# Starting credits for six cross-engine semaphores, with the matching waits re-based, in the raw-block similarity and upsampling kernel

A Trainium2 kernel in raw Bass, reviewed for correctness before it was run.

## The reference

~~~python
import numpy as np
import jax
import jax.numpy as jnp
def _softmax(x, axis=-1):
    return jax.nn.softmax(x, axis=axis)
def _gelu(x):
    return jax.nn.gelu(x, approximate=True)
def _silu(x):
    return jax.nn.silu(x)
def _sigmoid(x):
    return jax.nn.sigmoid(x)
def _layernorm(x, axis=-1, eps=1e-5):
    m = jnp.mean(x, axis=axis, keepdims=True)
    v = jnp.var(x, axis=axis, keepdims=True)
    return (x - m) / jnp.sqrt(v + eps)
def _scatter_add(tgt, idx, src, axis=0):
    return tgt.at[idx].add(src)
def _segment_sum(src, seg, n):
    return jax.ops.segment_sum(src, seg, n)
kernel_name = 'mk_conv_seq_d1_conv_nchw16_fcec8b'
def setup_inputs(seed: int = 0):
    np.random.seed(seed)
    _w = jnp.asarray
    def _rec_inputs():
        import jax
        import jax.numpy as jnp
        _gk = jax.random.key(seed)
        x = -0.003879 + 1.002 * jax.random.normal(jax.random.fold_in(_gk, 1), (1, 16, 88, 88), jnp.float32)
        return x
    x = _rec_inputs()
    def _L0_conv_setup():
        import jax, jax.numpy as jnp
        import numpy as np
        NMEM, NSEQ, C, WF, HF = (30, 16, 256, 22, 22)
        WL, HL = (88, 88)
        ALPHA = 20.0
        def _bilinear(x, size):
            return jax.image.resize(x, x.shape[:-2] + tuple(size), method='bilinear', antialias=False)
        key = jax.random.key(seed)
        k1, k2, k3, k4 = jax.random.split(key, 4)
        return {'test_scores': jax.random.normal(k1, (1, NSEQ, WL, HL), jnp.float32), 'train_labels': jax.random.uniform(k2, (NMEM, NSEQ, WL, HL), jnp.float32), 'test_feat': jax.random.normal(k3, (1, NSEQ, C, WF, HF), jnp.float32), 'train_feats': jax.random.normal(k4, (NMEM, NSEQ, C, WF, HF), jnp.float32), 'softmax_temp': jnp.full((1,), 50.0, jnp.float32)}
    _L0_conv_all = _L0_conv_setup()
    _L0_conv_in = {k: v for k, v in _L0_conv_all.items() if k in ('train_labels', 'test_feat', 'train_feats', 'softmax_temp', )}
    del _L0_conv_all
    return {
        "x": x,
        "L0_conv_train_labels": _L0_conv_in["train_labels"],
        "L0_conv_test_feat": _L0_conv_in["test_feat"],
        "L0_conv_train_feats": _L0_conv_in["train_feats"],
        "L0_conv_softmax_temp": _L0_conv_in["softmax_temp"],
    }
def reference(x, L0_conv_train_labels, L0_conv_test_feat, L0_conv_train_feats, L0_conv_softmax_temp):
    import jax
    import jax.numpy as jnp
    def _L0_conv_ref(test_scores, train_labels, test_feat, train_feats, softmax_temp):
        import jax, jax.numpy as jnp
        import numpy as np
        NMEM, NSEQ, C, WF, HF = (30, 16, 256, 22, 22)
        WL, HL = (88, 88)
        ALPHA = 20.0
        def _bilinear(x, size):
            return jax.image.resize(x, x.shape[:-2] + tuple(size), method='bilinear', antialias=False)
        nmem, nseq, c, wf, hf = train_feats.shape
        _, _, wl, hl = test_scores.shape
        p2 = wf * hf
        tr = jnp.transpose(train_feats, (1, 2, 0, 3, 4)).reshape(nseq, c, nmem * p2)
        te = jnp.transpose(test_feat, (1, 2, 0, 3, 4)).reshape(nseq, c, p2)
        tr = tr / jnp.sqrt(jnp.einsum('bij,bij->bj', tr, tr))[:, None, :]
        te = te / jnp.sqrt(jnp.einsum('bij,bij->bj', te, te))[:, None, :]
        sim = jnp.einsum('bij,bik->bjk', te, tr)
        sim = sim.reshape(nseq, p2, nmem, p2).transpose(2, 0, 1, 3)
        labels_down = _bilinear(train_labels, (wf, hf)).reshape(nmem, nseq, p2)
        p = jax.nn.softmax(softmax_temp * sim, axis=3)
        pmt_down = jnp.einsum('mnij,mnj->mni', p, labels_down).reshape(nmem, nseq, wf, hf)
        pmt = _bilinear(pmt_down, (wl, hl))
        mean = jnp.mean(pmt, axis=0, keepdims=True)
        std = jnp.std(pmt, axis=0, ddof=1, keepdims=True)
        certainty = jnp.exp(ALPHA / (1.0 + std ** 2) - ALPHA)
        return certainty * mean + test_scores
    def _gn(v, G=8, eps=1e-5):
        B_, C_, H_, W_ = v.shape
        g = v.reshape(B_, G, C_ // G, H_, W_)
        m = jnp.mean(g, axis=(2, 3, 4), keepdims=True)
        s = jnp.var(g, axis=(2, 3, 4), keepdims=True)
        return ((g - m) / jnp.sqrt(s + eps)).reshape(v.shape)
    def _ln_c(v, eps=1e-6):
        m = jnp.mean(v, axis=1, keepdims=True)
        s = jnp.var(v, axis=1, keepdims=True)
        return (v - m) / jnp.sqrt(s + eps)
    def _ln_t(v, eps=1e-5):
        m = jnp.mean(v, axis=-1, keepdims=True)
        s = jnp.var(v, axis=-1, keepdims=True)
        return (v - m) / jnp.sqrt(s + eps)
    def _to_tokens(v):
        B_, C_, H_, W_ = v.shape
        return v.reshape(B_, C_, H_ * W_).transpose(0, 2, 1)
    def _from_tokens(t, like):
        B_, C_, H_, W_ = like.shape
        return t.transpose(0, 2, 1).reshape(B_, C_, H_, W_)
    x = _L0_conv_ref(x, L0_conv_train_labels, L0_conv_test_feat, L0_conv_train_feats, L0_conv_softmax_temp)
    return x
_drawn_inputs = setup_inputs
def setup_inputs(seed=0):
    import zlib
    import numpy as np
    out = dict(_drawn_inputs(seed))
    spreads = {}
    factors = {'L0_conv_train_labels': 6.938, 'L0_conv_test_feat': 6.713, 'L0_conv_train_feats': 6.945}
    for name, (base, spread) in spreads.items():
        noise = np.random.default_rng([zlib.crc32(name.encode()), seed]).standard_normal(out[name].shape)
        drawn = base * np.exp(spread * noise) if base else spread * noise
        out[name] = jnp.asarray(drawn.astype(out[name].dtype))
    for name, factor in factors.items():
        out[name] = (out[name] * factor).astype(out[name].dtype)
    return out
~~~

## The kernel before

This version passed the check below.

~~~python
from contextlib import ExitStack
import concourse.bass as bass
from concourse import mybir
ALU = mybir.AluOpType
ACT = mybir.ActivationFunctionType
AX = mybir.AxisListType
F32 = mybir.dt.float32
F32R = mybir.dt.float32r
I32 = mybir.dt.int32
BF16 = mybir.dt.bfloat16
P = 128
NMEM, NSEQ, C, WF, HF = 30, 16, 256, 22, 22
WL, HL = 88, 88
PIX = WF * HF
CC = C // P
KT = 4
KP = PIX // KT
ZC = 32
U = 6
BODIES = NMEM // U
PAIRS = NMEM * NSEQ
NCOL = PAIRS + NSEQ
AHEAD = U - 1
ROWS = NMEM // 2
WIN = 5
WP = WIN * WF
WINDOWS = [4 * w for w in range(5)] + [HF - WIN]
IMG = 120
BATCHES = NMEM * NSEQ // IMG
UPS = 4
VAR = 16 + 2
ALPHA = 20.0
STEPS = 3
RSQ = 3 + 3 * STEPS
MAGIC = 0x5F3759DF
def upsampling():
    import numpy as np
    def line(n_in, n_out):
        w = np.zeros((n_in, n_out), np.float32)
        for o in range(n_out):
            at = (o + 0.5) * n_in / n_out - 0.5
            lo = int(np.floor(at))
            for i, f in ((lo, 1 - (at - lo)), (lo + 1, at - lo)):
                w[min(max(i, 0), n_in - 1), o] += f
        return w
    rows = line(WF, WL)
    up = np.zeros((WIN, WF, VAR, WL), np.float32)
    for k in range(16):
        v, f = k // UPS, (k % UPS + 0.5) / UPS
        up[v, :, k] = (1 - f) * rows
        up[v + 1, :, k] = f * rows
    up[0, :, 16] = rows
    up[WIN - 1, :, 17] = rows
    return up.reshape(WP, VAR * WL)
def selector():
    import numpy as np
    s = np.zeros((KT, ZC // 2, 2, 2, ZC // 2), np.float32)
    for r in range(ZC // 2):
        for d in range(2):
            s[:, r, d, d, r] = 1.0
    return s.reshape(P, ZC)
def build(nc, x, labels, test_feat, train_feats, temp, c_ident, c_sel, c_up, out):
    with ExitStack() as ctx:
        def sb(name, shape, dt=F32):
            return ctx.enter_context(nc.sbuf_tensor(name, shape, dt))
        def ps(name, shape):
            return ctx.enter_context(nc.psum_tensor(name, shape, F32))
        def sem(name):
            return ctx.enter_context(nc.semaphore(name))
        raw_all = sb("raw_all", [P, U, CC, PIX])
        raw = [raw_all[:, s] for s in range(U)]
        hi = [sb(f"hi{s}", [P, CC, PIX], F32R) for s in range(U)]
        lo = [sb(f"lo{s}", [P, CC, PIX], F32R) for s in range(U)]
        sq = [sb(f"sq{s}", [P, CC, PIX]) for s in range(2)]
        sumsq = [sb(f"sumsq{s}", [P, KT, P]) for s in range(2)]
        norms = sb("norms", [P, 2 * KT, 32])
        seed = sb("seed", [P, 2 * KT])
        root_a = sb("root_a", [P, 2 * KT])
        root_b = sb("root_b", [P, 2 * KT])
        rk = [sb(f"rk{s}", [P, 2 * KT]) for s in range(U // 2)]
        prob = [sb(f"prob{s}", [KP, KT, PIX]) for s in range(2)]
        lab = sb("lab", [KP, NMEM * NSEQ, KT])
        z_all = sb("z_all", [KP, ROWS * 258])
        z = [sb(f"z{s}", [KP, KT * ZC]) for s in range(2)]
        z_zero = sb("z_zero", [KP, ZC])
        te_raw = sb("te_raw", [P, CC, PIX])
        te_sq = sb("te_sq", [P, CC, PIX])
        te_ss = sb("te_ss", [P, PIX])
        te_r = sb("te_r", [P, PIX])
        te_a = sb("te_a", [P, PIX])
        te_b = sb("te_b", [P, PIX])
        te_hi = sb("te_hi", [P, CC, PIX], F32R)
        te_lo = sb("te_lo", [P, CC, PIX], F32R)
        sums = [sb(f"sums{g}", [P, PIX]) for g in range(2)]
        rden = sb("rden", [WP, 6, 2, ROWS])
        down = sb("down", [WP, 6, NSEQ * NMEM + NSEQ])
        ident = sb("ident", [P, P])
        ones = sb("ones", [P, P])
        sel = sb("sel", [P, ZC])
        tempc = sb("tempc", [P, 1])
        s_bank = [ps(f"s_bank{b}", [P, 512]) for b in range(KT)]
        n_bank = ps("n_bank", [P, 512])
        pv_bank = [ps(f"pv_bank{g}", [P, 512]) for g in range(2)]
        m_bank = ps("m_bank", [P, 512])
        const_in = sem("const_in")
        lab_in = sem("lab_in")
        te_in = sem("te_in")
        tr_in = [sem(f"tr_in{s}") for s in range(U)]
        x_in = sem("x_in")
        inited = sem("inited")
        lab_sum = sem("lab_sum")
        lab_turned = sem("lab_turned")
        lab_kept = sem("lab_kept")
        squared = sem("squared")
        rounded = sem("rounded")
        rest = sem("rest")
        added = sem("added")
        normed = sem("normed")
        root = sem("root")
        scored = sem("scored")
        exped = sem("exped")
        z_ready = sem("z_ready")
        z_built = sem("z_built")
        weighed = sem("weighed")
        kept = sem("kept")
        gathered = sem("gathered")
        divided = sem("divided")
        te_squared = sem("te_squared")
        te_added = sem("te_added")
        te_summed = sem("te_summed")
        te_root = sem("te_root")
        te_scaled = sem("te_scaled")
        te_rounded = sem("te_rounded")
        te_ready = sem("te_ready")
        centred = sem("centred")
        upped = sem("upped")
        up_squared = sem("up_squared")
        up_read = sem("up_read")
        up_reduced = sem("up_reduced")
        tail = sem("tail")
        tail_exp = sem("tail_exp")
        out_done = sem("out_done")
        tr_v = train_feats.rearrange("m n (p c) h w -> m n p c (h w)", c=CC)
        te_v = test_feat.rearrange("o n (p c) h w -> (o n) p c (h w)", c=CC)
        lab_v = labels.rearrange("m n (y r) x -> (m n) y r x", r=UPS)
        flat = raw_all[:, :, :, :].rearrange("p u c k -> p (u c k)")
        lab_raw = flat[0:IMG, 0:WF * 2 * HL].rearrange("p (y r x) -> p y r x", r=2, x=HL)
        lab_rows = sb("lab_rows", [IMG, WF, HF, 2])
        lab_down = sb("lab_down", [IMG, PIX])
        up32 = flat[0:WP, 0:VAR * WL].rearrange("p (v y) -> p v y", v=VAR)
        at = VAR * WL
        xin, mean, var = (
            flat[0:WL, at + NSEQ * HL * b:at + NSEQ * HL * (b + 1)].rearrange("p (n x) -> p n x", x=HL)
            for b in range(3)
        )
        up = sb("up", [WP, VAR, WL], F32R)
        down_hi = sb("down_hi", [WP, 6, NSEQ * NMEM + NSEQ], F32R)
        down_lo = sb("down_lo", [WP, 6, NSEQ * NMEM + NSEQ], F32R)
        up_sq = [prob[b][0:WL, 0, 0:NSEQ * NMEM] for b in range(2)]
        xm = sb("xm", [WL, NSEQ * HL])
        zeros = sb("zeros", [P, 512], BF16)
        bias = sb("bias", [P, 1])
        z_rows = z_all[:, :].rearrange("p (r x) -> p r x", r=ROWS)
        z_labels = z_rows[:, :, 0:256:ZC].rearrange("p r (b t) -> p r b t", b=2)
        centring = sem("centring")
        def tiles_of(ap):
            return ap.rearrange("p (t k) -> p t k", t=KT)
        def flat_of(ap):
            return ap.rearrange("p n x -> p (n x)")
        def lab_of(n):
            return lab[:, :, :].rearrange("p (r b n) t -> p r b n t", b=2, n=NSEQ)[:, :, :, n, :]
        def down_at(n):
            return down[:, :, bass.ds(n * NMEM, NMEM)].rearrange("p w (g r) -> p w g r", g=2)
        block = ctx.enter_context(nc.Block())
        @block.sync
        def _(sp):
            sp.dma_start(ident[:, :], c_ident).then_inc(const_in, 16)
            sp.dma_start(sel[:, :], c_sel).then_inc(const_in, 16)
            sp.dma_start(tempc[:, :], temp.rearrange("(o t) -> o t", o=1).broadcast_to((P, 1))).then_inc(const_in, 16)
            sp.dma_start(te_raw[:, :, :], te_v[0]).then_inc(te_in, 16)
            for b in range(BATCHES):
                if b:
                    sp.wait_ge(lab_sum, 2 * b)
                sp.dma_start(lab_raw, lab_v[b * IMG:(b + 1) * IMG, :, 1:3, :]).then_inc(lab_in, 16)
            sp.wait_ge(lab_sum, 2 * BATCHES)
            for u in range(U):
                sp.dma_start(raw[u], tr_v[u, 0]).then_inc(tr_in[u], 16)
            def refill(q, m, n, u):
                sp.wait_ge(squared, q - U + 1)
                sp.wait_ge(rounded, q - U + 1)
                sp.wait_ge(rest, q - U + 1)
                sp.dma_start(raw[u], tr_v[m, n]).then_inc(tr_in[u], 16)
            def bodies(n, i0):
                with sp.Fori(i0, BODIES) as i:
                    for u in range(U):
                        refill(n * NMEM + i * U + u, i * U + u, n, u)
            bodies(0, 1)
            with sp.Fori(1, NSEQ) as n:
                sp.wait_ge(te_scaled, n * CC)
                sp.dma_start(te_raw[:, :, :], te_v[n]).then_inc(te_in, 16)
                bodies(n, 0)
            for u in range(AHEAD):
                refill(PAIRS + u, u, 0, u)
            sp.wait_ge(squared, PAIRS + AHEAD)
            sp.wait_ge(rounded, PAIRS + AHEAD)
            sp.wait_ge(rest, PAIRS + AHEAD)
            sp.dma_start(up32, c_up.rearrange("p (v y) -> p v y", v=VAR)).then_inc(x_in, 16)
            sp.dma_start(xin, x.rearrange("o n y x -> y (o n) x")).then_inc(x_in, 16)
            sp.wait_ge(tail, 4)
            sp.dma_start(out.rearrange("o n y x -> y (o n) x"), var).then_inc(out_done, 16)
            sp.wait_ge(out_done, 16)
        @block.scalar
        def _(act):
            act.sem_inc(exped, KT)
            def prepare(q, s, loads, late=True):
                act.wait_ge(tr_in[s], loads * 16)
                if late or q >= 2:
                    act.wait_ge(added, q - 1)
                act.activation(sq[s % 2][:, :, :], raw[s], ACT.Square).then_inc(squared, 1)
                if late:
                    act.wait_ge(scored, (q - U + 1) * KT)
                act.copy(hi[s][:, :, :], raw[s]).then_inc(rounded, 1)
            def exps(q, duo, u, tiles):
                if 0 in tiles:
                    act.wait_ge(root, (duo + 1) * RSQ)
                    act.wait_ge(weighed, q + 1)
                for t in tiles:
                    act.wait_ge(scored, q * KT + t + 1)
                    act.activation(prob[u % 2][:, t, :], s_bank[t][0:KP, 0:PIX], ACT.Exp,
                                   scale=rk[u // 2][0:KP, (u % 2) * KT + t:(u % 2) * KT + t + 1]).then_inc(exped, 1)
            for q in range(AHEAD):
                prepare(q, q, 1, late=False)
            with act.Fori(0, NSEQ) as n:
                act.wait_ge(te_in, n * 16 + 16)
                act.wait_ge(te_ready, n)
                act.activation(te_sq[:, :, :], te_raw[:, :, :], ACT.Square).then_inc(te_squared, 1)
                act.wait_ge(te_scaled, n * CC + CC)
                act.wait_ge(scored, n * (NMEM * KT))
                act.copy(te_hi[:, :, :], te_sq[:, :, :]).then_inc(te_rounded, 1)
                with act.Fori(0, BODIES) as i:
                    for u in range(U):
                        q = n * NMEM + i * U + u
                        duo = n * (NMEM // 2) + i * (U // 2) + u // 2
                        exps(q, duo, u, (0, 1))
                        prepare(q + AHEAD, (u + AHEAD) % U, n * BODIES + i + ((u + AHEAD) // U + 1))
                        exps(q, duo, u, (2, 3))
            def read_up(j, x):
                act.wait_ge(upped, j + 1)
                if not (isinstance(j, int) and j < 2):
                    act.wait_ge(up_reduced, j - 1)
                k = x if isinstance(x, int) else (x[1])
                at = x if isinstance(x, int) else x[0]
                act.activation(up_sq[k % 2], s_bank[k % 4][0:WL, 0:PAIRS], ACT.Square).then_inc(up_squared, 1)
                act.copy(mean[:, :, at], s_bank[k % 4][0:WL, PAIRS:PAIRS + NSEQ]).then_inc(up_read, 1)
            act.wait_ge(x_in, 32)
            act.copy(up[:, :, :], up32).then_inc(centred, 1)
            act.sem_inc(up_read, 4)
            act.wait_ge(weighed, PAIRS + 2)
            for j in (0, 1):
                read_up(j, j)
            with act.Fori(0, 5) as w:
                for k in range(16):
                    j = w * 16 + (2 + k)
                    read_up(j, (j, 2 + k))
            for j in range(82, WL):
                read_up(j, j)
            act.wait_ge(tail, 2)
            act.activation(xm[:, :], xm[:, :], ACT.Exp, scale=ALPHA, bias=bias[0:WL, 0:1]).then_inc(tail_exp, 1)
        @block.gpsimd
        def _(pool):
            pool.memset(ones[:, :], 1.0).then_inc(inited, 1)
            pool.memset(z_all[:, :], 0.0).then_inc(inited, 1)
            pool.memset(zeros[:, :], 0.0).then_inc(inited, 1)
            pool.memset(bias[:, :], -ALPHA).then_inc(inited, 1)
            for s in range(2):
                pool.memset(sumsq[s][:, :, :], 1.0).then_inc(inited, 1)
            pool.wait_ge(inited, 2)
            pool.memset(z_rows[:, :, 1:257:ZC], 1.0).then_inc(inited, 1)
            with pool.Fori(0, NSEQ) as n:
                with pool.Fori(0, BODIES) as i:
                    pool.wait_ge(z_built, n + 1)
                    for u in range(U):
                        pool.wait_ge(weighed, n * NMEM + i * U + (u + 1))
                        pool.tensor_copy(z[u % 2][:, :], z_all[:, bass.ds((i * U + u) * (KT * ZC), KT * ZC)]).then_inc(z_ready, 1)
        @block.vector
        def _(dve):
            def newton(r, a, b, square, out, s, base):
                bits = r.bitcast(I32)
                dve.tensor_scalar(bits, square.bitcast(I32), 1, None, ALU.arith_shift_right).then_inc(s, 1)
                dve.wait_ge(s, base + 1)
                dve.tensor_scalar(bits, bits, -1.0, float(MAGIC), ALU.mult, ALU.add).then_inc(s, 1)
                for k in range(STEPS):
                    at = base + 2 + 3 * k
                    dve.wait_ge(s, at)
                    dve.tensor_tensor(a, r, r, ALU.mult).then_inc(s, 1)
                    dve.wait_ge(s, at + 1)
                    dve.scalar_tensor_tensor(out=b, in0=a, scalar=-0.5, in1=square, op0=ALU.mult, op1=ALU.mult).then_inc(s, 1)
                    dve.wait_ge(s, at + 2)
                    dve.scalar_tensor_tensor(out=out if k == STEPS - 1 else r, in0=b, scalar=1.5, in1=r,
                                             op0=ALU.add, op1=ALU.mult).then_inc(s, 1)
            def prepare(q, s, late=True):
                dve.wait_ge(squared, q + 1)
                if late or q >= 2:
                    dve.wait_ge(normed, q - 1)
                dve.tensor_tensor(sumsq[s % 2][:, :, 0:KP], tiles_of(sq[s % 2][:, 0, :]), tiles_of(sq[s % 2][:, 1, :]),
                                  ALU.add).then_inc(added, 1)
                dve.wait_ge(rounded, q + 1)
                dve.tensor_tensor(lo[s][:, :, :], raw[s], hi[s][:, :, :].bitcast(F32), ALU.subtract).then_inc(rest, 1)
            def roots(duo, s, late=True):
                dve.wait_ge(normed, duo * 2 + 2)
                dve.transpose(norms[:, :, :].rearrange("p a b -> p (a b)"), n_bank[:, 0:2 * P]).then_inc(root, 1)
                dve.wait_ge(root, duo * RSQ + 1)
                if late:
                    dve.wait_ge(exped, (duo - U // 2) * (2 * KT) + (2 * KT + KT))
                newton(seed[:, :], root_a[:, :], root_b[:, :], norms[:, :, 0], rk[s][:, :], root, duo * RSQ + 1)
            for b in range(BATCHES):
                dve.wait_ge(lab_in, 16 * b + 16)
                mid = lab_raw.rearrange("p y r (x q) -> p y r x q", q=UPS)
                dve.tensor_tensor(lab_rows[:, :, :, :], mid[:, :, 0, :, 1:3], mid[:, :, 1, :, 1:3], ALU.add).then_inc(lab_sum, 1)
                dve.wait_ge(lab_sum, 2 * b + 1)
                if b:
                    dve.wait_ge(lab_turned, KT * b)
                dve.tensor_tensor(lab_down[:, :].rearrange("p (y x) -> p y x", y=WF), lab_rows[:, :, :, 0], lab_rows[:, :, :, 1],
                                  ALU.add).then_inc(lab_sum, 1)
                for t in range(KT):
                    dve.wait_ge(lab_turned, KT * b + t + 1)
                    dve.tensor_scalar(lab[:, b * IMG:(b + 1) * IMG, t], s_bank[t][0:KP, 0:IMG], 0.25, None,
                                      ALU.mult).then_inc(lab_kept, 1)
            dve.wait_ge(inited, 7)
            dve.wait_ge(const_in, 48)
            for q in range(AHEAD):
                prepare(q, q, late=False)
                if q % 2:
                    roots(q // 2, q // 2, late=False)
            dve.wait_ge(lab_kept, BATCHES * KT)
            with dve.Fori(0, NSEQ) as n:
                dve.wait_ge(z_ready, n * NMEM)
                dve.tensor_copy(z_labels, lab_of(n)).then_inc(z_built, 1)
                dve.wait_ge(te_squared, n + 1)
                dve.tensor_tensor(te_ss[:, :], te_sq[:, 0, :], te_sq[:, 1, :], ALU.add).then_inc(te_added, 1)
                dve.wait_ge(te_summed, n + 1)
                newton(te_r[:, :], te_a[:, :], te_b[:, :], m_bank[:, 0:PIX], te_r[:, :], te_root, n * (RSQ - 1))
                dve.wait_ge(te_root, n * (RSQ - 1) + (RSQ - 1))
                for c in range(CC):
                    dve.scalar_tensor_tensor(out=te_sq[:, c, :].rearrange("p (x y) -> p x y", x=HF),
                                             in0=te_raw[:, c, :].rearrange("p (y x) -> p x y", y=WF),
                                             scalar=tempc[:, 0:1],
                                             in1=te_r[:, :].rearrange("p (y x) -> p x y", y=WF),
                                             op0=ALU.mult, op1=ALU.mult).then_inc(te_scaled, 1)
                dve.wait_ge(te_rounded, n + 1)
                dve.tensor_tensor(te_lo[:, :, :], te_sq[:, :, :], te_hi[:, :, :].bitcast(F32), ALU.subtract).then_inc(te_ready, 1)
                with dve.Fori(0, BODIES) as i:
                    for u in range(U):
                        v = u + AHEAD
                        prepare(n * NMEM + i * U + v, v % U)
                        if v % 2:
                            roots(n * (NMEM // 2) + i * (U // 2) + v // 2, v % U // 2)
                dve.wait_ge(weighed, n * NMEM + (NMEM + 2))
                dve.wait_ge(gathered, n)
                for g in range(2):
                    dve.tensor_copy(sums[g][:, :], pv_bank[g][:, 0:PIX]).then_inc(kept, 1)
                dve.wait_ge(gathered, n + 1)
                quot = m_bank[0:WP, 0:12 * ZC].rearrange("p (w g d r) -> p w g d r", w=6, g=2, d=2)
                dve.reciprocal(rden[:, :, :, :], quot[:, :, :, 1, 0:ROWS]).then_inc(divided, 1)
                dve.wait_ge(divided, n * 2 + 1)
                dve.tensor_tensor(down_at(n), quot[:, :, :, 0, 0:ROWS], rden[:, :, :, :], ALU.mult).then_inc(divided, 1)
            dve.wait_ge(divided, 2 * NSEQ)
            down4 = down[:, :, 0:PAIRS].rearrange("p w (n m) -> p w n m", m=NMEM)
            for w in range(6):
                dve.tensor_reduce(down[:, w, PAIRS:], down4[:, w], AX.X, ALU.add).then_inc(centring, 1)
            dve.wait_ge(centring, 6)
            dve.tensor_scalar(down[:, :, PAIRS:], down[:, :, PAIRS:], 1.0 / NMEM, None, ALU.mult).then_inc(centring, 1)
            dve.wait_ge(centring, 7)
            for w in range(6):
                dve.tensor_tensor(down4[:, w], down4[:, w],
                                  down[:, w, PAIRS:].rearrange("p (n o) -> p n o", o=1).broadcast_to((WP, NSEQ, NMEM)), ALU.subtract).then_inc(centring, 1)
            dve.wait_ge(centring, 13)
            dve.tensor_copy(down_hi[:, :, :], down[:, :, :]).then_inc(centring, 1)
            dve.wait_ge(centring, 14)
            dve.tensor_tensor(down_lo[:, :, :], down[:, :, :], down_hi[:, :, :].bitcast(F32), ALU.subtract).then_inc(centring, 1)
            def reduce(j, k, x):
                dve.wait_ge(up_squared, j + 1)
                dve.tensor_reduce(var[:, :, x], up_sq[k % 2].rearrange("p (n m) -> p n m", m=NMEM), AX.X,
                                  ALU.add).then_inc(up_reduced, 1)
            for j in (0, 1):
                reduce(j, j, j)
            with dve.Fori(0, 5) as w:
                for k in range(16):
                    reduce(w * 16 + (2 + k), 2 + k, w * 16 + (2 + k))
            for j in range(82, WL):
                reduce(j, j, j)
            dve.wait_ge(up_reduced, WL)
            dve.tensor_scalar(xm[:, :], flat_of(var), 1.0 / (NMEM - 1), 1.0, ALU.mult, ALU.add).then_inc(tail, 1)
            dve.wait_ge(tail, 1)
            dve.reciprocal(xm[:, :], xm[:, :]).then_inc(tail, 1)
            dve.wait_ge(tail_exp, 1)
            dve.wait_ge(up_read, WL + 4)
            dve.tensor_tensor(xm[:, :], xm[:, :], flat_of(mean), ALU.mult).then_inc(tail, 1)
            dve.wait_ge(tail, 3)
            dve.tensor_tensor(flat_of(var), xm[:, :], flat_of(xin), ALU.add).then_inc(tail, 1)
        @block.tensor
        def _(pe):
            pe.sem_inc(weighed, 2)
            def norm(q, s, duo):
                pe.wait_ge(added, q + 1)
                if s % 2 == 0 and not (isinstance(duo, int) and duo == 0):
                    pe.wait_ge(root, (duo - 1) * RSQ + 1)
                at = s % 2 * P
                for g in range(4):
                    mm = pe.matmul(n_bank[32 * g:32 * g + 32, at:at + P], ones[:, 0:32], sumsq[s % 2][:, :, 32 * g:32 * g + 32],
                                   start=True, stop=True)
                mm.then_inc(normed, 1)
            def scores(q, s, t):
                if t == 0:
                    pe.wait_ge(rest, q + 1)
                pe.wait_ge(exped, q * KT + (t + 1))
                for k, (part, c, te) in enumerate([(hi, 0, te_hi), (hi, 0, te_lo), (hi, 1, te_hi), (hi, 1, te_lo),
                                                   (lo, 0, te_hi), (lo, 1, te_hi)]):
                    mm = pe.matmul(s_bank[t][0:KP, 0:PIX], part[s][:, c, t * KP:(t + 1) * KP], te[:, c, :],
                                   start=(k == 0), stop=(k == 5))
                mm.then_inc(scored, 1)
            def weigh(q, u):
                pe.wait_ge(z_ready, q + 1)
                pe.wait_ge(exped, q * KT + 2 * KT)
                for t in range(KT):
                    mm = pe.matmul(pv_bank[u % 2][32 * t:32 * t + 32, 0:PIX], z[u % 2][:, t * ZC:(t + 1) * ZC], prob[u % 2][:, t, :],
                                   start=False, stop=False, skip_group_check=True)
                mm.then_inc(weighed, 1)
            pe.wait_ge(const_in, 48)
            for b in range(BATCHES):
                pe.wait_ge(lab_sum, 2 * b + 2)
                for t in range(KT):
                    if b:
                        pe.wait_ge(lab_kept, KT * (b - 1) + t + 1)
                    pe.transpose(s_bank[t][0:KP, 0:IMG], lab_down[:, t * KP:(t + 1) * KP], ident[0:IMG, 0:IMG]).then_inc(lab_turned, 1)
            pe.wait_ge(lab_kept, BATCHES * KT)
            pe.wait_ge(inited, 7)
            for q in range(AHEAD):
                norm(q, q, q // 2)
            with pe.Fori(0, NSEQ) as n:
                pe.wait_ge(kept, n * 2)
                for g in range(2):
                    for t in range(KT):
                        pe.matmul(pv_bank[g][32 * t:32 * t + 32, 0:PIX], zeros[0:KP, 0:32], zeros[0:KP, 0:PIX],
                                  start=True, stop=False, skip_group_check=True)
                pe.wait_ge(te_added, n + 1)
                pe.wait_ge(divided, n * 2)
                pe.matmul(m_bank[:, 0:PIX], ones[:, :], te_ss[:, :], start=True, stop=True).then_inc(te_summed, 1)
                with pe.Fori(0, BODIES) as i:
                    pe.wait_ge(te_ready, n + 1)
                    for u in range(U):
                        q = n * NMEM + i * U + u
                        scores(q, u, 0)
                        scores(q, u, 1)
                        if u:
                            weigh(n * NMEM + i * U + (u - 1), u - 1)
                        scores(q, u, 2)
                        scores(q, u, 3)
                        v = u + AHEAD
                        norm(n * NMEM + i * U + v, v % U, n * (NMEM // 2) + i * (U // 2) + v // 2)
                    weigh(n * NMEM + i * U + (U - 1), U - 1)
                pe.wait_ge(kept, n * 2 + 2)
                for w in range(6):
                    for g in range(2):
                        at = (2 * w + g) * ZC
                        mm = pe.matmul(m_bank[0:WP, at:at + ZC], sums[g][:, WINDOWS[w] * WF:WINDOWS[w] * WF + WP], sel[:, :],
                                       start=True, stop=True)
                mm.then_inc(gathered, 1)
            def upsample(j, b, k, hi_w, lo_w):
                pe.wait_ge(up_read, j + 1)
                pe.matmul(s_bank[b][0:WL, 0:NCOL], up[:, k, :], hi_w, start=True, stop=False)
                pe.matmul(s_bank[b][0:WL, 0:NCOL], up[:, k, :], lo_w, start=False, stop=True).then_inc(upped, 1)
            pe.wait_ge(exped, PAIRS * KT + KT)
            pe.wait_ge(centred, 1)
            pe.wait_ge(centring, 15)
            for j in (0, 1):
                upsample(j, j % 4, 16, down_hi[:, 0, :], down_lo[:, 0, :])
            with pe.Fori(0, 5) as w:
                for k in range(16):
                    upsample(w * 16 + (2 + k), (2 + k) % 4, k, down_hi[:, w, :], down_lo[:, w, :])
            for j in range(82, WL):
                upsample(j, j % 4, j - 82 + 12 if j < 86 else 17, down_hi[:, 5, :], down_lo[:, 5, :])
_INS = ["x", "L0_conv_train_labels", "L0_conv_test_feat", "L0_conv_train_feats", "L0_conv_softmax_temp"]
def kernel(**inputs):
    import numpy as np
    import concourse.bacc as bacc
    from concourse.bass_utils import run_bass_kernel_spmd
    nc = bacc.Bacc("TRN2", target_bir_lowering=False, num_devices=1)
    arrays = {name: np.ascontiguousarray(inputs[name]) for name in _INS}
    arrays |= {"c_ident": np.eye(P, dtype=np.float32), "c_sel": selector(), "c_up": upsampling()}
    args = [nc.dram_tensor(name, a.shape, mybir.dt.from_np(a.dtype), kind="ExternalInput").ap() for name, a in arrays.items()]
    out = nc.dram_tensor("out", (1, NSEQ, WL, HL), F32, kind="ExternalOutput").ap()
    build(nc, *args, out)
    r = run_bass_kernel_spmd(nc, [arrays], core_ids=[0])
    return r.results[0]["out"]
~~~

## The change

Several waits inside the sequence loops asked for a count of zero on the first trip and relied on that being trivially met. The change gives `scored`, `te_ready`, `z_ready`, `kept`, `divided` and `gathered` a starting credit from the engine that already increments them. Every wait on those semaphores is raised by the same amount. The first trip then waits for a real increment, as `exped`, `weighed` and `up_read` already do, and the ordering on later trips is unchanged.

~~~diff
--- before.py
+++ after.py
@@ -217,26 +217,26 @@
                 if late or q >= 2:
                     act.wait_ge(added, q - 1)
                 act.activation(sq[s % 2][:, :, :], raw[s], ACT.Square).then_inc(squared, 1)
                 if late:
-                    act.wait_ge(scored, (q - U + 1) * KT)
+                    act.wait_ge(scored, (q - U + 2) * KT)
                 act.copy(hi[s][:, :, :], raw[s]).then_inc(rounded, 1)
             def exps(q, duo, u, tiles):
                 if 0 in tiles:
                     act.wait_ge(root, (duo + 1) * RSQ)
                     act.wait_ge(weighed, q + 1)
                 for t in tiles:
-                    act.wait_ge(scored, q * KT + t + 1)
+                    act.wait_ge(scored, q * KT + (KT + t + 1))
                     act.activation(prob[u % 2][:, t, :], s_bank[t][0:KP, 0:PIX], ACT.Exp,
                                    scale=rk[u // 2][0:KP, (u % 2) * KT + t:(u % 2) * KT + t + 1]).then_inc(exped, 1)
             for q in range(AHEAD):
                 prepare(q, q, 1, late=False)
             with act.Fori(0, NSEQ) as n:
                 act.wait_ge(te_in, n * 16 + 16)
-                act.wait_ge(te_ready, n)
+                act.wait_ge(te_ready, n + 1)
                 act.activation(te_sq[:, :, :], te_raw[:, :, :], ACT.Square).then_inc(te_squared, 1)
                 act.wait_ge(te_scaled, n * CC + CC)
-                act.wait_ge(scored, n * (NMEM * KT))
+                act.wait_ge(scored, n * (NMEM * KT) + KT)
                 act.copy(te_hi[:, :, :], te_sq[:, :, :]).then_inc(te_rounded, 1)
                 with act.Fori(0, BODIES) as i:
                     for u in range(U):
                         q = n * NMEM + i * U + u
@@ -275,8 +275,9 @@
             for s in range(2):
                 pool.memset(sumsq[s][:, :, :], 1.0).then_inc(inited, 1)
             pool.wait_ge(inited, 2)
             pool.memset(z_rows[:, :, 1:257:ZC], 1.0).then_inc(inited, 1)
+            pool.sem_inc(z_ready, 1)
             with pool.Fori(0, NSEQ) as n:
                 with pool.Fori(0, BODIES) as i:
                     pool.wait_ge(z_built, n + 1)
                     for u in range(U):
@@ -312,8 +313,11 @@
                 dve.wait_ge(root, duo * RSQ + 1)
                 if late:
                     dve.wait_ge(exped, (duo - U // 2) * (2 * KT) + (2 * KT + KT))
                 newton(seed[:, :], root_a[:, :], root_b[:, :], norms[:, :, 0], rk[s][:, :], root, duo * RSQ + 1)
+            dve.sem_inc(te_ready, 1)
+            dve.sem_inc(kept, 2)
+            dve.sem_inc(divided, 2)
             for b in range(BATCHES):
                 dve.wait_ge(lab_in, 16 * b + 16)
                 mid = lab_raw.rearrange("p y r (x q) -> p y r x q", q=UPS)
                 dve.tensor_tensor(lab_rows[:, :, :, :], mid[:, :, 0, :, 1:3], mid[:, :, 1, :, 1:3], ALU.add).then_inc(lab_sum, 1)
@@ -333,9 +337,9 @@
                 if q % 2:
                     roots(q // 2, q // 2, late=False)
             dve.wait_ge(lab_kept, BATCHES * KT)
             with dve.Fori(0, NSEQ) as n:
-                dve.wait_ge(z_ready, n * NMEM)
+                dve.wait_ge(z_ready, n * NMEM + 1)
                 dve.tensor_copy(z_labels, lab_of(n)).then_inc(z_built, 1)
                 dve.wait_ge(te_squared, n + 1)
                 dve.tensor_tensor(te_ss[:, :], te_sq[:, 0, :], te_sq[:, 1, :], ALU.add).then_inc(te_added, 1)
                 dve.wait_ge(te_summed, n + 1)
@@ -355,17 +359,17 @@
                         prepare(n * NMEM + i * U + v, v % U)
                         if v % 2:
                             roots(n * (NMEM // 2) + i * (U // 2) + v // 2, v % U // 2)
                 dve.wait_ge(weighed, n * NMEM + (NMEM + 2))
-                dve.wait_ge(gathered, n)
+                dve.wait_ge(gathered, n + 1)
                 for g in range(2):
                     dve.tensor_copy(sums[g][:, :], pv_bank[g][:, 0:PIX]).then_inc(kept, 1)
-                dve.wait_ge(gathered, n + 1)
+                dve.wait_ge(gathered, n + 2)
                 quot = m_bank[0:WP, 0:12 * ZC].rearrange("p (w g d r) -> p w g d r", w=6, g=2, d=2)
                 dve.reciprocal(rden[:, :, :, :], quot[:, :, :, 1, 0:ROWS]).then_inc(divided, 1)
-                dve.wait_ge(divided, n * 2 + 1)
+                dve.wait_ge(divided, n * 2 + 3)
                 dve.tensor_tensor(down_at(n), quot[:, :, :, 0, 0:ROWS], rden[:, :, :, :], ALU.mult).then_inc(divided, 1)
-            dve.wait_ge(divided, 2 * NSEQ)
+            dve.wait_ge(divided, 2 * NSEQ + 2)
             down4 = down[:, :, 0:PAIRS].rearrange("p w (n m) -> p w n m", m=NMEM)
             for w in range(6):
                 dve.tensor_reduce(down[:, w, PAIRS:], down4[:, w], AX.X, ALU.add).then_inc(centring, 1)
             dve.wait_ge(centring, 6)
@@ -400,8 +404,10 @@
             dve.tensor_tensor(flat_of(var), xm[:, :], flat_of(xin), ALU.add).then_inc(tail, 1)
         @block.tensor
         def _(pe):
             pe.sem_inc(weighed, 2)
+            pe.sem_inc(scored, KT)
+            pe.sem_inc(gathered, 1)
             def norm(q, s, duo):
                 pe.wait_ge(added, q + 1)
                 if s % 2 == 0 and not (isinstance(duo, int) and duo == 0):
                     pe.wait_ge(root, (duo - 1) * RSQ + 1)
@@ -419,9 +425,9 @@
                     mm = pe.matmul(s_bank[t][0:KP, 0:PIX], part[s][:, c, t * KP:(t + 1) * KP], te[:, c, :],
                                    start=(k == 0), stop=(k == 5))
                 mm.then_inc(scored, 1)
             def weigh(q, u):
-                pe.wait_ge(z_ready, q + 1)
+                pe.wait_ge(z_ready, q + 2)
                 pe.wait_ge(exped, q * KT + 2 * KT)
                 for t in range(KT):
                     mm = pe.matmul(pv_bank[u % 2][32 * t:32 * t + 32, 0:PIX], z[u % 2][:, t * ZC:(t + 1) * ZC], prob[u % 2][:, t, :],
                                    start=False, stop=False, skip_group_check=True)
@@ -437,18 +443,18 @@
             pe.wait_ge(inited, 7)
             for q in range(AHEAD):
                 norm(q, q, q // 2)
             with pe.Fori(0, NSEQ) as n:
-                pe.wait_ge(kept, n * 2)
+                pe.wait_ge(kept, n * 2 + 2)
                 for g in range(2):
                     for t in range(KT):
                         pe.matmul(pv_bank[g][32 * t:32 * t + 32, 0:PIX], zeros[0:KP, 0:32], zeros[0:KP, 0:PIX],
                                   start=True, stop=False, skip_group_check=True)
                 pe.wait_ge(te_added, n + 1)
-                pe.wait_ge(divided, n * 2)
+                pe.wait_ge(divided, n * 2 + 2)
                 pe.matmul(m_bank[:, 0:PIX], ones[:, :], te_ss[:, :], start=True, stop=True).then_inc(te_summed, 1)
                 with pe.Fori(0, BODIES) as i:
-                    pe.wait_ge(te_ready, n + 1)
+                    pe.wait_ge(te_ready, n + 2)
                     for u in range(U):
                         q = n * NMEM + i * U + u
                         scores(q, u, 0)
                         scores(q, u, 1)
@@ -458,9 +464,9 @@
                         scores(q, u, 3)
                         v = u + AHEAD
                         norm(n * NMEM + i * U + v, v % U, n * (NMEM // 2) + i * (U // 2) + v // 2)
                     weigh(n * NMEM + i * U + (U - 1), U - 1)
-                pe.wait_ge(kept, n * 2 + 2)
+                pe.wait_ge(kept, n * 2 + 4)
                 for w in range(6):
                     for g in range(2):
                         at = (2 * w + g) * ZC
                         mm = pe.matmul(m_bank[0:WP, at:at + ZC], sums[g][:, WINDOWS[w] * WF:WINDOWS[w] * WF + WP], sel[:, :],
~~~

## The check

The check is the build for the chip, then a run in the instruction-level simulator with its race detector on. The run must end, and the outputs must be finite and agree with the reference within bounds. The ways it can end:

A. it passes
B. a data race: two accesses to the same memory (SBUF, PSUM or DRAM) that nothing orders, a PSUM bank conflict among them
C. a semaphore race: a wait that different increments can meet, or an increment or clear that is not ordered with a wait and can change what the wait sees
D. deadlock or hang: instructions wait on each other for ever, whether the build finds the cycle, the simulator stops, or the run times out
E. NaN or inf turns up in an output or on the way
F. wrong values: finite, but they differ from the reference by more than the check allows
G. a read of memory that was never written or still holds another tile's data, or an access out of bounds
H. the build refuses the kernel: no space, an operand or instruction that the hardware rules do not allow, or a check of the builder such as low-precision accumulation
I. the chip stops the program with an error

## The review, before the run

The change touches no operand, shape, address or arithmetic. Only counts can break, so each re-based semaphore is checked for producer, credit and every waiter.

**`scored`, credit 4 from PE.** The only other increments are the four `mm.then_inc(scored, 1)` per pair.
- `exps` waits for `q * KT + (KT + t + 1)`. For q=0, t=0 that is 5, reached only after the first real score group.
- `prepare` is called with q+5, so `(q - U + 2) * KT` becomes 4(q+1). That means 4q real groups, so pairs up to q-1 have released `hi`. The old wait guarded the same point.
- `te_hi` waits for `n * (NMEM * KT) + KT`, which is 124 at n=1: 120 real groups plus 4.
- No other wait on `scored` exists.

**`te_ready`, credit 1 from DVE.** ACT waits for n+1, which the credit meets at n=0 and the previous trip's `te_lo` meets later. PE waits for n+2, this trip's `te_lo`. The increment of trip n+1 needs `te_rounded`. ACT raises that only after all of trip n's scores, so no later increment overtakes PE's repeated body waits.

**`z_ready`, credit 1 from Pool.** DVE waits for `n * NMEM + 1`, meaning all copies of earlier trips are done before `z_labels` is overwritten. `weigh` waits for q+2, meaning copy q is done. Pool issues its credit before its loop and without needing `z_built`, so DVE's first wait cannot form a cycle. The `z_all` memsets are still ordered for DVE by `dve.wait_ge(inited, 7)`.

**`kept`, credit 2 from DVE.** Two copies are made per trip. PE waits for `n * 2 + 2` before zeroing `pv_bank`, and for `n * 2 + 4` before gathering `sums`. At n=0 these are 2 (credit) and 4 (both copies).

**`divided`, credit 2 from DVE.** Two increments come per trip. PE's `n * 2 + 2` protects `m_bank` from the next sum matmul. DVE's `n * 2 + 3` is the reciprocal of this trip. The closing `2 * NSEQ + 2` is 34 = 32 + 2.

**`gathered`, credit 1 from PE.** DVE waits for n+1 before overwriting `sums`, and for n+2 before reading the quotients. The real increment of trip n needs `kept` at 2n+4. DVE raises that after its n+1 wait, so the two are ordered.

**Deadlock.** The DVE and PE credits stand ahead of any wait on their own engine. Pool's stands after `pool.wait_ge(inited, 2)`, which Pool's own memsets meet. No engine needs another to advance before issuing its credit. First-trip waits resolve as: ACT `te_ready` 1, PE `kept` 2 and `divided` 2, DVE `z_ready` 1 and `gathered` 1.

**Semaphore races.** Each credit comes from the engine that makes all later increments, so no semaphore gains a second producer. A credit is a sequencer increment, but no engine instruction incrementing that semaphore precedes it, so the two cannot swap. The old code passed with the same form: `act.sem_inc(exped, KT)`, `pe.sem_inc(weighed, 2)`, `act.sem_inc(up_read, 4)`.

**Data and PSUM.** For n≥1 each wait demands the same real events as before. For n=0 it demands strictly more. `s_bank` reuse still rests on `exped`, `z` and `prob` reuse on `weighed`, `raw` reuse on `squared`/`rounded`/`rest`; all are untouched. Accumulation flags in `pv_bank` are unchanged.

**Build.** Wait expressions remain affine in n and i. A few distinct sums are new, such as n+2 on PE, so register pressure hardly moves. Using `sem_inc` on the vector and gpsimd engines is new here, though ACT and PE already use the call.

The least trusted place is the `scored` set. It has three waiters of different form and a credit of KT, so an offset of one tile would expose `s_bank` or `hi`. The numbers above close it.

Chances: A 94%, B 1%, C 2%, D 1%, E 0.3%, F 0.4%, G 0.3%, H 0.8%, I 0.2%.

Forecast: A

## The result

The version passed the check.

## Which parts matter

Each of these was run through the same check:

- the change without its part at lines 235 to 279 (from `act.wait_ge(te_ready, n)`) of the kernel before: deadlocked ("DeadlockException: Deadlock detected! / simulate(): machine quiescent with 5 timeline(s) still parked — deadlock: /   core 0 I-137: parked on SemWait { wait: SyncWait { sync_type: semaphore, id: 114, ant_name: Some("squared"), wait_mode: sem_ge_reg, wait_value: None, wait_reg: Some("SP_tmp_75") }, receive_overhead_ns: 0 }")
- the change without its part at lines 359 to 404 (from `dve.wait_ge(gathered, n)`) of the kernel before: deadlocked ("DeadlockException: Deadlock detected! / simulate(): machine quiescent with 7 timeline(s) still parked — deadlock: /   core 0 I-1090: parked on SemWait { wait: SyncWait { sync_type: semaphore, id: 133, ant_name: Some("te_rounded"), wait_mode: sem_ge_reg, wait_value: None, wait_reg: Some("DVE_tmp_1036") }, receive_overhead_ns: 7 }")
- the change without its part at lines 447 to 462 (from `pe.wait_ge(divided, n * 2)`) of the kernel before: read memory that it had not written, or went out of bounds ("RuntimeError: Attempt to read data for sbuf tensor te_hi (id: 43) accessed memory that's uninitialized")

## Why

The version holds because each credit on the six semaphores is matched in every wait on that semaphore, and each credit comes before its own engine needs any other engine. The runs with a part left out show three ways in which a partial edit fails.

**`z_ready`: the credit breaks a cycle on the first trip.** Pool issues `pool.sem_inc(z_ready, 1)` before its loop, then waits at `pool.wait_ge(z_built, n + 1)` before its first copy. DVE waits at `dve.wait_ge(z_ready, n * NMEM + 1)`, which is 1 at n=0, and only after that makes the copy that raises `z_built`.

Without lines 235 to 279 the credit is gone. Pool then waits for `z_built` 1, and DVE holds that increment behind a wait for a first `z_ready`. The run deadlocked.

The printed line shows SP on `squared`, which fits. Five early squares free the refills for q=6 to 10, and q=11 needs 6. SP is only downstream. The credit carries no data, since the clearing of `z_all` is ordered by `dve.wait_ge(inited, 7)`.

**`scored`: credit and waits must move together.** In code order, ACT's `act.wait_ge(scored, n * (NMEM * KT) + KT)` stands before the `te_hi` copy that raises `te_rounded`. DVE's `dve.wait_ge(te_rounded, n + 1)` stands before the `te_lo` subtract that raises `te_ready`. PE's `pe.wait_ge(te_ready, n + 2)` stands before the first score.

Without lines 359 to 404, `pe.sem_inc(scored, KT)` is missing. ACT then wants 4 at n=0 and has 0. ACT waits for PE's scores, PE waits for DVE's `te_ready`, and DVE waits for ACT's `te_rounded`. The run deadlocked and names DVE parked on `te_rounded`. With the credit, 4 is met at n=0, and 124 at n=1 is 120 real groups plus 4.

**`te_ready`: a credit with a wait left low opens a read.** DVE adds 1 at its start. PE's wait for n+2 therefore means that this trip's `te_lo` is done, and so `te_hi` before it.

Without lines 447 to 462 PE waits for only 1 at n=0, which the credit meets. PE then runs the first matmul of `scores` before ACT has written `te_hi`. The run stopped on uninitialised `te_hi`.

**`kept`, `divided` and `gathered`, by counting.**
- PE's `pe.wait_ge(kept, n * 2 + 4)` is the credit of 2 plus both `sums` copies of the trip.
- PE's `pe.wait_ge(divided, n * 2 + 2)` keeps `m_bank` until the earlier quotients are read, and DVE's `n * 2 + 3` is this trip's reciprocal.
- DVE's `gathered` waits of n+1 and n+2 stand for the previous and the present gather.

Left at their old numbers, the `kept` and `divided` waits would be met by the credit, up to one trip early. That could expose `sums`, `pv_bank`, `m_bank`, `rden` or `down`; the partial runs stopped on the first trip, before any of these could be exposed.

**What the evidence does not settle.** Each run left out several lines at once and shows only the first failure. The lowered `te_ready` and `scored` waits on ACT in the first run, the `divided` waits in the second, and the `kept` and `divided` waits in the third were never tested alone. The waits in `prepare`, `exps` and `weigh`, DVE's `z_ready` wait, PE's first `kept` wait and the three DVE credits were left out in no partial run. Their correctness rests on the passing run and on the counts.

## On a chip

The Trainium skill's PSUM page says that a sequencer-only increment can fire before earlier engine work has completed. The credits are harmless in that respect, because by the code none of them announces data and every data handover still counts on increments attached to engine instructions. Nothing shown ran this version on a chip, so its real timing there stays open.

## The review in hindsight

The forecast was right. The deciding step was to pair each credit with every waiter by number: "PE waits for n+2, this trip's `te_lo`" and "which is 124 at n=1: 120 real groups plus 4". The partial runs failed at `te_ready` and, by the counts, at `scored` and `z_ready`, and the review had counted all three. It also saw that Pool's credit comes "before its loop and without needing `z_built`", which is the cycle that the first partial run falls into.

One real gap is in the choice of the least trusted place. It named the `scored` set, but gave as the danger an offset that "would expose `s_bank` or `hi`". The nearer failure of that set is a deadlock: ACT's `te_hi` wait, DVE's `te_rounded` wait and PE's `te_ready` wait close a loop when the credit is missing. The deadlock paragraph resolves the first-trip waits of five semaphores and leaves out this `scored` wait, though the number 4 at n=0 follows from the formula that the review quoted.

## What to carry to other kernels

When a semaphore is given a starting credit, list every wait on it on every engine and raise each by the same amount. In the runs above, raised waits without their credit deadlocked, and a credit with a wait left low let a matmul read `te_hi` before it was written. Work out the first trip with real numbers, and check that the engine issuing the credit does so before it waits on anyone who needs it. When a deadlock report names a waiter, follow the chain to the missing increment, because the engine printed may only be downstream.
